# A change to a kernel

A Trainium2 kernel in raw Bass. Each change is traced through the code before it is run; then its result is given, and at the end why.

## The inputs

From the reference program:

~~~python
kernel_name = 'mk_seq_postln_d2_jaxref_r4_c0d7a4'
~~~

The reference program's inputs, by name, type and shape:

~~~text
L0_attn_x: float32 [4, 1024, 256]
L0_attn_Wq: float32 [256, 256]
L0_attn_Wk: float32 [256, 256]
L0_attn_Wv: float32 [256, 256]
L0_attn_Wo: float32 [256, 256]
L0_attn_Wg: float32 [16, 256]
L0_attn_bg: float32 [16]
L0_ffn_router_DE: float32 [256, 8]
L0_ffn_w_in_shared_FD: float32 [512, 256]
L0_ffn_w_out_shared_DF: float32 [256, 512]
L0_ffn_w_swiglu_FD: float32 [512, 256]
L0_ffn_w_in_eDF: float32 [8, 256, 512]
L0_ffn_w_swiglu_eDF: float32 [8, 256, 512]
L0_ffn_w_out_eFD: float32 [8, 512, 256]
L1_attn_Wk: float32 [256, 256]
L1_attn_bk: float32 [256]
L1_attn_Wq: float32 [256, 256]
L1_attn_bq: float32 [256]
L1_attn_Wv: float32 [256, 256]
L1_attn_bv: float32 [256]
L1_attn_Wlr: float32 [256, 1]
L1_attn_blr: float32 [1]
L1_attn_W1: float32 [256, 256]
L1_attn_b1: float32 [256]
L1_attn_W2: float32 [256, 256]
L1_attn_b2: float32 [256]
L1_ffn_W1: float32 [1024, 256]
L1_ffn_b1: float32 [1024]
L1_ffn_W2: float32 [256, 1024]
L1_ffn_b2: float32 [256]
~~~

## The kernel

This version passes the check below. Parts that the changes do not touch are left out, as marked.

~~~python
from contextlib import ExitStack
import concourse.bass as bass
from concourse import mybir
F32 = mybir.dt.float32
F32R = mybir.dt.float32r
BF16 = mybir.dt.bfloat16
I32 = mybir.dt.int32
U32 = mybir.dt.uint32
ALU = mybir.AluOpType
ACT = mybir.ActivationFunctionType
AX = mybir.AxisListType
P = 128
B, S, D = 4, 1024, 256
NTOK = B * S
NT = NTOK // P
NC = S // P
G = D // P
# ... lines 18 to 46 left out
def build_attention(nc, io, mem):
    X, XT, ident = mem["X"], mem["XT"], mem["ident"]
    with ExitStack() as c2:
        def sb(name, shape, dt=F32):
            return c2.enter_context(nc.sbuf_tensor("a_" + name, shape, dt))
# ... lines 52 to 82 left out
        mv = [sb(f"mv{p}", [P, B, 2]) for p in range(2)]
        nmean = sb("nmean", [P, B])
        shift = [sb(f"shift{p}", [P, B]) for p in range(2)]
        rstd = [sb(f"rstd{p}", [P, B]) for p in range(2)]
        nt, na = sb("nt", [P, B]), sb("na", [P, B])
# ... lines 88 to 101 left out
        o_ready, res_done, bn_done, ag_done, nw = (sem(k) for k in ("o_ready", "res_done", "bn_done", "ag_done", "nw"))
        sh_done, xn_done, xnt_ready, xnt_read, r_ready, r_read = (
            sem(k) for k in ("sh_done", "xn_done", "xnt_ready", "xnt_read", "r_ready", "r_read"))
# ... lines 105 to 109 left out
        with nc.Block() as block:
            @block.sync
            def _(sp):
# ... lines 113 to 143 left out
                def residual_in(T):
                    sp.dma_start(X[:, 4 * T:4 * T + 4, :], io["x"][:, T * P:(T + 1) * P, :].rearrange("b p d -> p b d")).then_inc(x_in, 16)
# ... lines 146 to 167 left out
            def _(pe):
# ... lines 169 to 220 left out
                def turn_x(j):
                    pe.wait_ge(xn_done, j + 1)
                    pe.wait_ge(v_read, 3 * min(j + 7, NT))
                    if j >= 1:
                        pe.wait_ge(xnt_read, j)
                    for g in range(G):
                        mm = pe.transpose(bV[:, HALF + g * P:HALF + (g + 1) * P], X[:, j, g * P:(g + 1) * P], ident[:, :])
                    mm.then_inc(xnt_ready, 1)
# ... lines 229 to 281 left out
                for n in range(FIRST, LAST):
# ... lines 283 to 305 left out
                    if tile(n - 6):
                        turn_x(n - 6)
# ... lines 308 to 312 left out
            def _(act):
                def project(Q):
# ... lines 315 to 318 left out
                    act.activation(nb[:, :], bQ[:, :], ACT.Relu, scale=-s).then_inc(n_done, 1)
                    act.activation(rb[Q % 2][:, :], bQ[:, :], ACT.Relu, scale=s).then_inc(qk_read, 1)
                    act.wait_ge(n_done, Q + 1)
                    act.activation(eb[Q % 2][:, :], nb[:, :], ACT.Exp, scale=-1.0).then_inc(qk_read, 1)
                def gates(T):
# ... lines 324 to 327 left out
                    act.activation(gT[T % 2][:, :], bY[:, Z0:Z0 + P], ACT.Sigmoid, bias=bg[:, 0:1]).then_inc(sig_done, 1)
                def values(j):
# ... lines 330 to 334 left out
                    for e in range(2):
                        act.activation(vz[j % 2][:, e, :, 16 * e:16 * e + 16], bV[:, 0:D].rearrange("p (x e c) -> p x e c", x=8, e=2)[:, :, e, :],
                                       ACT.Copy).then_inc(v_read, 1)
                    act.activation(vp[j % 2][:, :], bV[:, 0:D], ACT.Copy).then_inc(v_read, 1)
                def masked_q(j):
# ... lines 340 to 343 left out
                    for e in range(2):
                        act.activation(qm[j % 2][:, :, e, :], qk[T % 2][:, 0, :, b * P:(b + 1) * P], ACT.Copy, scale=hmask[:, e:e + 1]).then_inc(qm_done, 1)
                def keep_x(j):
                    act.wait_ge(xnt_ready, j + 1)
                    act.activation(XT[:, :, j * P:(j + 1) * P], bV[:, HALF:HALF + D].rearrange("p (g t) -> p g t", g=G), ACT.Copy).then_inc(xnt_read, 1)
                def score(j):
                    act.wait_ge(r_ready, j + 1)
                    act.activation(mem["score"][:, j, :], bY[:, R0:R0 + E8], ACT.Copy).then_inc(r_read, 1)
                def normalize(j):
                    T, b = divmod(j, 4)
                    act.wait_ge(sh_done, T + 1)
                    act.activation(X[:, j, :], X[:, j, :], ACT.Identity, bias=shift[T % 2][:, b:b + 1], scale=rstd[T % 2][:, b:b + 1]).then_inc(xn_done, 1)
                def y_out(j):
# ... lines 357 to 359 left out
                    act.activation(yT[j % 2][:, :, :].rearrange("p g t -> p (g t)"), bY[:, 0:D], ACT.Copy).then_inc(yt_done, 1)
# ... lines 361 to 387 left out
            def _(v):
                for t in vz:
                    v.memset(t[:, :, :, :], 0.0)
                v.memset(nt[:, :], 0.0).then_inc(mem["begun"], 1)
# ... lines 392 to 452 left out
                def residual(j):
# ... lines 454 to 457 left out
                    v.tensor_tensor(X[:, j, :], bK[:, 0:D], X[:, j, :], ALU.add).then_inc(res_done, 1)
# ... lines 459 to 461 left out
                    v.bn_stats(stat[:, :], X[:, j, :]).then_inc(bn_done, 1)
                    v.wait_ge(bn_done, j + 1)
                    if T >= 2 and b == 0:
                        v.wait_ge(sh_done, T - 1)
                    v.bn_aggr(mv[T % 2][:, b, :], stat[:, :]).then_inc(ag_done, 1)
# ... lines 467 to 484 left out
            def _(pool):
# ... lines 486 to 496 left out
                def spread(T):
                    n = SP_OPS * T
                    def link(ins):
                        nonlocal n
                        n += 1
                        ins.then_inc(nw, 1)
                        pool.wait_ge(nw, n)
                    pool.wait_ge(ag_done, 4 * (T + 1))
                    if T >= 2:
                        pool.wait_ge(xn_done, 4 * (T - 1))
                    y = rstd[T % 2][:, :]
                    link(pool.tensor_scalar(nt[:, :], mv[T % 2][:, :, 1], 1.0, EPS, ALU.mult, ALU.add))
                    link(pool.tensor_scalar(y.bitcast(I32), nt[:, :].bitcast(I32), -0.5, float(0x5F3759DF), ALU.mult, ALU.add))
                    for _ in range(3):
                        link(pool.tensor_tensor(na[:, :], y, y, ALU.mult))
                        link(pool.tensor_tensor(na[:, :], na[:, :], nt[:, :], ALU.mult))
                        link(pool.tensor_scalar(na[:, :], na[:, :], -0.5, 1.5, ALU.mult, ALU.add))
                        link(pool.tensor_tensor(y, na[:, :], y, ALU.mult))
                    link(pool.tensor_scalar(nmean[:, :], mv[T % 2][:, :, 0], -1.0, 0.0, ALU.mult, ALU.add))
                    pool.tensor_tensor(shift[T % 2][:, :], nmean[:, :], y, ALU.mult).then_inc(sh_done, 1)
                    pool.wait_ge(sh_done, T + 1)
# ... lines 518 to 524 left out
def build_shared_and_routes(nc, io, mem):
    X, XT, Win_s, Wsw_s, Wout = mem["X"], mem["XT"], mem["Win_s"], mem["Wsw_s"], mem["Wout"]
    FC, RING = F // P, 6
    with ExitStack() as c2:
        def sb(name, shape, dt=F32):
            return c2.enter_context(nc.sbuf_tensor("r_" + name, shape, dt))
# ... lines 531 to 569 left out
        with nc.Block() as block:
# ... lines 571 to 580 left out
            def _(pe):
                def up(i):
                    q, f = divmod(i, FC)
                    wait(pe, silu_done, i - 1)
                    for g in range(G):
                        mm = pe.matmul(bA[i % 2][:, :], Win_s[:, g, f * P:(f + 1) * P], XT[:, g, q * 512:(q + 1) * 512], start=(g == 0), stop=(g == G - 1))
                    mm.then_inc(mid_ready, 1)
                    wait(pe, h_done, i - 1)
                    for g in range(G):
                        mm = pe.matmul(bB[i % 2][:, :], Wsw_s[:, g, f * P:(f + 1) * P], XT[:, g, q * 512:(q + 1) * 512], start=(g == 0), stop=(g == G - 1))
                    mm.then_inc(sw_ready, 1)
                def down(q):
                    pe.wait_ge(h_done, FC * (q + 1))
                    if q == 0:
                        pe.wait_ge(ws_in, 16)
                    for k in range(4):
                        wait(pe, o_read, 2 * (q - 1) + k // 2 + 1)
                        for f in range(FC):
                            mm = pe.matmul(bO[k // 2][:, (k % 2) * D:(k % 2 + 1) * D], hT[:, (FC * q + f) % RING, k * P:(k + 1) * P], Wout[:, E8, f, :],
                                           start=(f == 0), stop=(f == FC - 1))
                        if k % 2 == 1:
                            mm.then_inc(o_ready, 1)
# ... lines 603 to 607 left out
                for i in range(NB * FC + 2):
                    if i < NB * FC:
                        up(i)
                    if i == 4:
                        count()
                    if i >= FC and i % FC == 1:
                        down(i // FC - 1)
            @block.scalar
            def _(act):
                for i in range(NB * FC):
# ... lines 618 to 624 left out
            def _(v):
# ... lines 626 to 637 left out
                def residual(q):
                    v.wait_ge(row_ready, 8 * (q + 1))
                    for k in range(2):
                        v.wait_ge(o_ready, 2 * q + k + 1)
                        xk = X[:, 4 * q + 2 * k:4 * q + 2 * k + 2, :].rearrange("p t d -> p (t d)")
                        v.tensor_tensor(xk, bO[k][:, :], xk, ALU.add).then_inc(o_read, 1)
                def dispatch(t):
                    p = t % RB
                    for k in range(2):
                        if t >= RB:
                            v.wait_ge(sent[p][k], 16 * (t // RB))
                        v.tensor_scalar(row[p][k][:, :], X[:, t, :], gate[:, t, k:k + 1], None, ALU.mult).then_inc(row_ready, 1)
                        v.tensor_copy(rix[p][k][:, :], mem["slot"][:, k, t:t + 1]).then_inc(rix_ready, 1)
                def top(lo, hi):
                    for t in range(lo, hi):
                        v.max(mem["topv"][:, t, :], mem["score"][:, t, :]).then_inc(mx_done, 1)
                def index(lo, hi):
                    for t in range(lo, hi):
# ... lines 656 to 683 left out
                link(v.tensor_tensor(base[:, :], ends[:, :], tiles[:, :], ALU.subtract))
                link(v.tensor_scalar(base[:, :], base[:, :], float(P), None, ALU.mult))
                link(v.tensor_tensor(off[:, :, :], incl[:, :, :], total[:, :, :], ALU.subtract))
                link(v.tensor_tensor(off[:, :, :], off[:, :, :], bR[:, 0:NT * E8].rearrange("p (t e) -> p t e", e=E8), ALU.add))
                link(v.tensor_tensor(off[:, :, :], off[:, :, :], base[:, :].unsqueeze(1).to_broadcast([P, NT, E8]), ALU.add))
                for k in range(2):
                    link(v.tensor_tensor(total[:, :, :], pick[k][:, :, :], off[:, :, :], ALU.mult))
                    link(v.tensor_reduce(slot_f[:, :], total[:, :, :], AX.X, ALU.add))
# ... lines 692 to 699 left out
                link(v.tensor_reduce(exf[:, :], cmp[:, :, :], AX.X, ALU.add))
# ... lines 701 to 704 left out
                for i in range(2 * FC, NB * FC + 2):
                    if i < NB * FC:
# ... lines 707 to 712 left out
                residual(NB - 1)
                v.wait_ge(o_read, 2 * NB)
# ... lines 715 to 726 left out
def build_expert_tiles(nc, mem, name_, count, shared, before={}, each={}, after={}):
    X, ident, Win, Wsw, Wout = mem["X"], mem["ident"], mem["Win"], mem["Wsw"], mem["Wout"]
    with ExitStack() as c2:
        def sb(name, shape, dt=F32):
            return c2.enter_context(nc.sbuf_tensor(name_ + name, shape, dt))
# ... lines 732 to 741 left out
        bX, bA, bB, bH, bO = bank("bX"), bank("bA"), bank("bB"), bank("bH"), bank("bO")
# ... lines 743 to 749 left out
        with nc.Block() as block:
            @block.sync
            def _(sp):
                if "sp" in before:
                    before["sp"](sp)
                def body(n, m, turn):
                    if has_(n, 0):
                        p = m % 2
                        wait(sp, xt_ready, n - 1)
                        src = X[:, bass.ds(n, 1), :].rearrange("p o d -> p (o d)") if shared else mem["rows"][bass.ds(n * P, P), :]
# ... lines 760 to 770 left out
            def _(pe):
# ... lines 772 to 783 left out
                def body(n, m, turn):
                    if m == 0:
                        held.clear()
                    if has_(n, 2):
                        pe.wait_ge(h_done, n - 1)
                        wait(pe, ht_read, n - 2)
                        for j in range(4):
                            mm = pe.transpose(bH[:, j * P:(j + 1) * P], h[:, j * P:(j + 1) * P], ident[:, :])
# ... lines 792 to 822 left out
            def _(act):
                if "act" in before:
                    before["act"](act)
                def body(n, m, turn):
                    if has_(n, 0):
                        act.wait_ge(xt_ready, n + 1)
                        wait(act, sw_ready, n - 1)
                        act.activation(xT[m % 2][:, :, :].rearrange("p g t -> p (g t)"), bX[:, 0:D], ACT.Copy).then_inc(xt_read, 1)
# ... lines 831 to 834 left out
                    if has_(n, 2) and not shared:
# ... lines 836 to 838 left out
                        act.activation(yo[m % 2][:, :], bO[:, 0:D], ACT.Copy).then_inc(o_read, 1)
                run(act, body)
            @block.vector
            def _(v):
                if "v" in before:
                    before["v"](v)
                def body(n, m, turn):
                    if has_(n, 2):
                        v.wait_ge(ht_ready, n - 1)
                        wait(v, o_ready, n - 2)
                        v.tensor_copy(hT[:, :], bH[:, :]).then_inc(ht_read, 1)
# ... lines 850 to 856 left out
                    if has_(n, 2) and shared:
                        v.wait_ge(o_ready, n - 1)
                        xj = X[:, bass.ds(n - 2, 1), :].rearrange("p o d -> p (o d)")
# ... lines 860 to 869 left out
NB = NTOK // 512
# ... lines 871 to 875 left out
def build_memory(nc, io, mem):
    X, XT, ident, slot = mem["X"], mem["XT"], mem["ident"], mem["slot"]
    with ExitStack() as c2:
        def sb(name, shape, dt=F32):
            return c2.enter_context(nc.sbuf_tensor("m_" + name, shape, dt))
# ... lines 881 to 889 left out
        bias = sb("bias", [P, 4, G])
# ... lines 891 to 893 left out
        stat, mv = sb("stat", [P, 4, 6]), sb("mv", [P, 4, 2])
        nt, na = sb("nt", [P, 4]), sb("na", [P, 4])
        rstd = [sb(f"rstd{p}", [P, 4]) for p in range(2)]
        shift = [sb(f"shift{p}", [P, 4]) for p in range(2)]
# ... lines 898 to 914 left out
        add1, add2, bn_done, ag_done, nw, sh_done = (sem(k) for k in ("add1", "add2", "bn_done", "ag_done", "nw", "sh_done"))
        xn_done, tx_ready, xt_read = sem("xn_done"), sem("tx_ready"), sem("xt_read")
# ... lines 917 to 929 left out
        with nc.Block() as block:
            @block.sync
            def _(sp):
                for dst, name in ((Wk, "m_Wk"), (Wv, "m_Wv"), (W1, "m_W1")):
                    sp.dma_start(dst[:, :, :], io[name].rearrange("(g p) n -> p g n", p=P)).then_inc(w_in, 16)
                sp.dma_start(bias[:, :, :], io["m_bias"]).then_inc(w_in, 16)
# ... lines 936 to 943 left out
            def _(pe):
                def tokens(q):
                    return lambda i: XT[:, i, q * 512:(q + 1) * 512]
                def turn_x(q):
                    if q >= 2:
                        pe.wait_ge(td1_read, 2 * (q - 1))
                    b = pair(q - 1, TX)
                    for k in range(4):
                        pe.wait_ge(xn_done, 4 * q + k + 1)
                        for g in range(G):
                            mm = pe.transpose(b[g][:, k * P:(k + 1) * P], X[:, 4 * q + k, g * P:(g + 1) * P], ident[:, :])
                    mm.then_inc(tx_ready, 1)
# ... lines 956 to 973 left out
                def second(q):
                    if q >= 1:
                        pe.wait_ge(td2_read, 2 * q)
                    pe.wait_ge(h1_done, 2 * (q + 1))
                    plane(pe, pair(q, Z2), W2, lambda i: h1[:, i, :]).then_inc(z2_ready, 1)
                def back(q):
                    if q + 1 < NB:
# ... lines 981 to 996 left out
                def turn_dz2(q):
                    if q + 1 < NB:
# ... lines 999 to 1024 left out
                turn_x(0)
# ... lines 1026 to 1034 left out
                for q in range(NB - 1):
                    second(q)
# ... lines 1037 to 1039 left out
                    turn_x(q + 1)
# ... lines 1041 to 1050 left out
                q = NB - 1
                second(q)
# ... lines 1053 to 1055 left out
                pe.wait_ge(th0_read, 2 * NB)
                queries(0, pair(q, KEY))
                pe.wait_ge(td1_read, 2 * (NB - 1))
# ... lines 1059 to 1061 left out
                pe.wait_ge(th1_read, 2 * NB)
# ... lines 1063 to 1066 left out
                pe.wait_ge(td2_read, 2 * NB)
# ... lines 1068 to 1072 left out
            def _(act):
                def normalize(q):
                    act.wait_ge(sh_done, q + 1)
                    for k in range(4):
                        act.activation(X[:, 4 * q + k, :], X[:, 4 * q + k, :], ACT.Identity, bias=shift[q % 2][:, k:k + 1],
                                       scale=rstd[q % 2][:, k:k + 1]).then_inc(xn_done, 1)
                def keep_x(q):
                    act.wait_ge(tx_ready, q + 1)
                    for g in range(G):
                        act.activation(XT[:, g, q * 512:(q + 1) * 512], pair(q - 1, TX)[g][:, :], ACT.Copy).then_inc(xt_read, 1)
                def keys(q):
# ... lines 1084 to 1086 left out
                    for g in range(G):
                        act.activation(h0[:, g, :], pair(q - 1, KEY)[g][:, :], ACT.Identity, bias=bias[:, 0, g:g + 1]).then_inc(k_read, 1)
                def targets(q):
# ... lines 1090 to 1092 left out
                    for g in range(G):
                        act.activation(vb[:, g, :], pair(q - 1, VAL)[g][:, :], ACT.Identity, bias=bias[:, 1, g:g + 1]).then_inc(v_read, 1)
                def rates(q):
# ... lines 1096 to 1098 left out
                    act.activation(alr[:, :], pair(q - 1, LR)[0][:, :], ACT.Sigmoid, bias=blr[:, 0:1]).then_inc(lr_read, 1)
                def first(q):
# ... lines 1101 to 1103 left out
                    for g in range(G):
                        act.activation(s1[:, g, :], pair(q - 1, Z1)[g][:, :], ACT.Sigmoid, bias=bias[:, 2, g:g + 1]).then_inc(s1_done, 1)
                def second(q):
                    act.wait_ge(z2_ready, q + 1)
                    if q >= 1:
                        act.wait_ge(dv2_done, 2 * q)
                    for g in range(G):
                        act.activation(s2[:, g, :], pair(q, Z2)[g][:, :], ACT.Sigmoid, bias=bias[:, 3, g:g + 1]).then_inc(s2_done, 1)
                def keep(name, b, read):
                    for k in range(2):
                        act.activation(tok[name][:, 2 * k:2 * k + 2, :].rearrange("p t d -> p (t d)"), b[k][:, :], ACT.Copy).then_inc(read, 1)
# ... lines 1115 to 1126 left out
                def queries(j, b):
                    act.wait_ge(q_ready, j + 1)
                    for g in range(G):
                        act.activation(XT[:, g, j * 512:(j + 1) * 512], b[g][:, :], ACT.Identity, bias=bq[:, g:g + 1]).then_inc(q_read, 1)
# ... lines 1131 to 1138 left out
                for q in range(NB - 1):
                    second(q)
# ... lines 1141 to 1148 left out
                    if q + 2 < NB:
                        normalize(q + 2)
                    keep_dz1(q)
                q = NB - 1
                act.wait_ge(wx_in, 16 * 4)
                second(q)
# ... lines 1155 to 1164 left out
            def _(v):
                def combine(q):
                    p, turn = q % 2, q // 2 + 1
                    x4 = X[:, 4 * q:4 * q + 4, :].rearrange("p t d -> p (t d)")
# ... lines 1169 to 1176 left out
                    for k in range(4):
                        v.bn_stats(stat[:, k, :], X[:, 4 * q + k, :]).then_inc(bn_done, 1)
                    v.wait_ge(bn_done, 4 * (q + 1))
                    if q >= 1:
                        v.wait_ge(sh_done, q)
                    for k in range(4):
                        v.bn_aggr(mv[:, k, :], stat[:, k, :]).then_inc(ag_done, 1)
                def scales(q):
                    v.wait_ge(ag_done, 4 * (q + 1))
                    if q >= 2:
                        v.wait_ge(xn_done, 4 * (q - 1))
                    rsqrt_group(v, nw, 12 * q, mv[:, :, 1], nt[:, :], na[:, :], rstd[q % 2][:, :])
                    v.wait_ge(nw, 12 * (q + 1))
                    v.scalar_tensor_tensor(out=shift[q % 2][:, :], in0=mv[:, :, 0], scalar=-1.0, in1=rstd[q % 2][:, :],
                                           op0=ALU.mult, op1=ALU.mult).then_inc(sh_done, 1)
                def first(q):
                    b = pair(q - 1, Z1)
                    for g in range(G):
# ... lines 1195 to 1197 left out
                        v.scalar_tensor_tensor(out=sl1[:, g, :], in0=b[g][:, :], scalar=bias[:, 2, g:g + 1], in1=s1[:, g, :],
# ... lines 1199 to 1211 left out
                    for g in range(G):
                        v.wait_ge(w1_done, 2 * q + g + 1)
                        v.tensor_tensor(dv1[:, g, :], s1[:, g, :], dv1[:, g, :], ALU.subtract).then_inc(dv1_done, 1)
                    v.wait_ge(v_read, 2 * (q + 1))
                    v.wait_ge(h1_done, 2 * (q + 1))
                    for g in range(G):
                        v.tensor_tensor(u[:, g, :], h1[:, g, :], vb[:, g, :], ALU.subtract).then_inc(u0_done, 1)
                def second(q):
                    b = pair(q, Z2)
                    for g in range(G):
                        v.wait_ge(s2_done, 2 * q + g + 1)
                        if q >= 1:
                            v.wait_ge(dv2_done, 2 * q)
                        v.scalar_tensor_tensor(out=sl2[:, g, :], in0=b[g][:, :], scalar=bias[:, 3, g:g + 1], in1=s2[:, g, :],
                                               op0=ALU.add, op1=ALU.mult).then_inc(sl2_done, 1)
                    for g in range(G):
                        v.wait_ge(sl2_done, 2 * q + g + 1)
                        v.wait_ge(u0_done, 2 * q + g + 1)
                        v.tensor_tensor(u[:, g, :], u[:, g, :], sl2[:, g, :], ALU.add).then_inc(u_done, 1)
                    v.wait_ge(lr_read, q + 1)
                    for g in range(G):
                        v.wait_ge(u_done, 2 * q + g + 1)
                        v.scalar_tensor_tensor(out=u[:, g, :], in0=u[:, g, :], scalar=CNST, in1=alr[:, :], op0=ALU.mult, op1=ALU.mult).then_inc(dp_done, 1)
                    if q >= 1:
                        v.wait_ge(dz2_done, 2 * q)
                    for g in range(G):
                        v.scalar_tensor_tensor(out=dv2[:, g, :], in0=s2[:, g, :], scalar=-1.0, in1=sl2[:, g, :],
                                               op0=ALU.add, op1=ALU.mult).then_inc(w2_done, 1)
                    for g in range(G):
                        v.wait_ge(w2_done, 2 * q + g + 1)
                        v.tensor_tensor(dv2[:, g, :], s2[:, g, :], dv2[:, g, :], ALU.subtract).then_inc(dv2_done, 1)
                    if q >= 1:
                        v.wait_ge(td2_ready, q)
                        v.wait_ge(bsum_done, q)
                    for g in range(G):
                        v.wait_ge(dv2_done, 2 * q + g + 1)
                        v.wait_ge(dp_done, 2 * q + g + 1)
                        v.tensor_tensor_reduce(dz2[:, g, :], u[:, g, :], dv2[:, g, :], 1.0, 0.0, ALU.mult, ALU.add,
                                               btmp[:, 2 + g:3 + g]).then_inc(dz2_done, 1)
# ... lines 1251 to 1273 left out
                scales(0)
                v.wait_ge(tern_in, 32)
                for k in range(2):
                    v.tensor_reduce(sums[:, k:k + 1], raw[k], AX.X, ALU.add, apply_absolute_value=True).then_inc(sums_done, 1)
# ... lines 1278 to 1282 left out
                scales(1)
                first(0)
                for q in range(NB):
                    second(q)
                    if q + 2 < NB:
                        combine(q + 2)
                        scales(q + 2)
                    back(q)
                    if q + 1 < NB:
# ... lines 1292 to 1305 left out
                v.wait_ge(bsum_done, NB)
                adamw(mem["bn"][:, :, :].rearrange("p k g -> p (k g)"), bias[:, 2:4, :].rearrange("p k g -> p (k g)"), bsum[:, :])
                v.wait_ge(g2_ready, NB)
                adamw(mem["W2n"][:, :, :].rearrange("p g d -> p (g d)"), W2[:, :, :].rearrange("p g d -> p (g d)"), gW[1][:, :])
                v.wait_ge(g1_ready, NB)
                adamw(mem["W1n"][:, :, :].rearrange("p g d -> p (g d)"), W1[:, :, :].rearrange("p g d -> p (g d)"), gW[0][:, :])
            @block.gpsimd
            def _(pool):
# ... lines 1314 to 1334 left out
                for q in range(5, NB):
                    fetch(q)
                pool.wait_ge(tern, 6)
def build_read_and_mlp(nc, io, mem, out):
    X, XT, ident, W1n, W2n, bn = mem["X"], mem["XT"], mem["ident"], mem["W1n"], mem["W2n"], mem["bn"]
    W1r, W2r = mem["ternary"]
    FC, AHEAD = 4 * D // P, 5
    with ExitStack() as c2:
        def sb(name, shape, dt=F32):
            return c2.enter_context(nc.sbuf_tensor("q_" + name, shape, dt))
        def sem(name):
            return c2.enter_context(nc.semaphore("q_" + name))
        def bank(name):
            return c2.enter_context(nc.psum_tensor("q_" + name, [P, 512], F32))
        Wq, bq = sb("Wq", [P, G, D]), sb("bq", [P, G])
        b1, b2 = sb("b1", [P, FC]), sb("b2", [P, D])
        h1, h2, s1, s2, sl, sm = (sb(k, [P, G, 512]) for k in ("h1", "h2", "s1", "s2", "sl", "sm"))
        xr = sb("xr", [P, 2, G, 512], F32R)
# ... lines 1353 to 1359 stand in the diff
        z2_ready, s2_done, sl2_done, h2_done, th_ready, res_done = (sem(k) for k in ("z2_ready", "s2_done", "sl2_done", "h2_done", "th_ready", "res_done"))
        tx_ready, hi_done, lo_done, u_ready, h_read, hl_done = (sem(k) for k in ("tx_ready", "hi_done", "lo_done", "u_ready", "h_read", "hl_done"))
        o_ready, b_done, out_done = sem("o_ready"), sem("b_done"), sem("out_done")
        bn1_done, ag1_done, bn2_done, ag2_done, nw, sh_done, xn_done, yn_done, y_out = (
            sem(k) for k in ("bn1_done", "ag1_done", "bn2_done", "ag2_done", "nw", "sh_done", "xn_done", "yn_done", "y_out"))
        def block_of(q):
            return 0 <= q < NB
        with nc.Block() as block:
            @block.sync
            def _(sp):
                sp.dma_start(Wq[:, :, :], io["m_Wq"].rearrange("(g p) n -> p g n", p=P)).then_inc(wq_in, 16)
# ... lines 1371 to 1373 left out
                for q in range(NB - 1):
                    sp.wait_ge(yn_done, 4 * (q + 1))
                    sp.dma_start(out[:, q * P:(q + 1) * P, :].rearrange("b p d -> p b d"), X[:, 4 * q:4 * q + 4, :]).then_inc(y_out, 16)
                q = NB - 1
                for k in range(4):
                    sp.wait_ge(yn_done, 4 * q + k + 1)
                    sp.dma_start(out[k, q * P:(q + 1) * P, :], X[:, 4 * q + k, :]).then_inc(y_out, 16)
                sp.wait_ge(y_out, 16 * (NB - 1 + 4))
            @block.tensor
            def _(pe):
                def first(q):
                    if q >= AHEAD:
                        pe.wait_ge(q_read, 2 * (q + 1 - AHEAD))
                    if q >= 2:
                        pe.wait_ge(lo_done, 2 * (q - 1))
                    plane(pe, RA, W1n, lambda i: XT[:, i, q * 512:(q + 1) * 512]).then_inc(z1_ready, 1)
                def second(q):
                    if q >= 1:
                        pe.wait_ge(res_done, 2 * q)
                    pe.wait_ge(h1_done, 2 * (q + 1))
                    plane(pe, RB, W2n, lambda i: h1[:, i, :]).then_inc(z2_ready, 1)
# ... lines 1395 to 1398 left out
                def turn_h(q):
                    pe.wait_ge(h2_done, 2 * (q + 1))
                    for k in range(4):
                        for g in range(G):
                            mm = pe.transpose(RB[k // 2][:, (k % 2) * D + g * P:(k % 2) * D + (g + 1) * P], h2[:, g, k * P:(k + 1) * P], ident[:, :])
                        if k % 2 == 1:
                            mm.then_inc(th_ready, 1)
                def turn_x(q):
                    if q + 1 < NB:
                        pe.wait_ge(sl1_done, 2 * (q + 2))
                    else:
                        pe.wait_ge(lo_done, 2 * q)
                    for k in range(4):
                        pe.wait_ge(xn_done, 4 * q + k + 1)
                        for g in range(G):
                            mm = pe.transpose(RA[g][:, k * P:(k + 1) * P], X[:, 4 * q + k, g * P:(g + 1) * P], ident[:, :])
                    mm.then_inc(tx_ready, 1)
                def up(q, f):
                    if f == 0:
                        pe.wait_ge(hi_done, 2 * (q + 1))
                        pe.wait_ge(lo_done, 2 * (q + 1))
                        if q == 0:
                            pe.wait_ge(q_read, 2 * (NB - AHEAD))
                    n = FC * q + f
                    if n >= 2:
                        pe.wait_ge(h_read, n - 1)
                    for g in range(G):
                        for part in range(2):
                            mm = pe.matmul(bH[f % 2][:, :], W1r[:, g, f * P:(f + 1) * P], xr[:, part, g, :],
                                           start=(g == 0 and part == 0), stop=(g == G - 1 and part == 1))
                    mm.then_inc(u_ready, 1)
                def down(q, f):
                    pe.wait_ge(hl_done, FC * q + f + 1)
                    if f == 0 and q >= 1:
                        pe.wait_ge(out_done, 2 * q)
                    for k in range(4):
                        for part in range(2):
                            mm = pe.matmul(bO[k // 2][:, (k % 2) * D:(k % 2 + 1) * D], hr[:, part, f % 4, k * P:(k + 1) * P], W2r[:, f, :],
# ... lines 1437 to 1443 stand in the diff
                    if q == 0:
                        queries(5, bH)
# ... lines 1446 to 1458 stand in the diff
                        queries(6, bO)
                    if block_of(t):
                        down(t, 2)
# ... lines 1462 to 1479 stand in the diff
                    act.wait_ge(z1_ready, q + 1)
                    if q >= 1:
                        act.wait_ge(sl1_done, 2 * q)
                    for g in range(G):
                        act.activation(s1[:, g, :], RA[g][:, :], ACT.Sigmoid, bias=bn[:, 0, g:g + 1]).then_inc(s1_done, 1)
                def second(q):
                    act.wait_ge(z2_ready, q + 1)
                    if q >= 1:
                        act.wait_ge(sl2_done, 2 * q)
                    for g in range(G):
                        act.activation(s2[:, g, :], RB[g][:, :], ACT.Sigmoid, bias=bn[:, 1, g:g + 1]).then_inc(s2_done, 1)
                def queries(q, n, b):
                    act.wait_ge(q_ready, n + 1)
                    for g in range(G):
                        act.activation(XT[:, g, q * 512:(q + 1) * 512], b[g][:, :], ACT.Identity, bias=bq[:, g:g + 1]).then_inc(q_read, 1)
                def x_hi(q):
                    act.wait_ge(tx_ready, q + 1)
                    for g in range(G):
                        act.activation(xr[:, 0, g, :], RA[g][:, :], ACT.Copy).then_inc(hi_done, 1)
                def hidden(q, f):
                    n = FC * q + f
                    act.wait_ge(u_ready, n + 1)
                    if n >= 2:
                        act.wait_ge(hl_done, n - 1)
                    act.activation(hf[f % 2][:, :], bH[f % 2][:, :], ACT.Relu, bias=b1[:, f:f + 1])
                    act.activation(hr[:, 0, f % 4, :], bH[f % 2][:, :], ACT.Relu, bias=b1[:, f:f + 1]).then_inc(h_read, 1)
# ... lines 1506 to 1519 stand in the diff
                    if q == 0:
                        act.wait_ge(wq_in, 32)
# ... lines 1522 to 1534 stand in the diff
                        queries(6, 1, bO)
# ... lines 1536 to 1545 stand in the diff
                    if q >= 1:
                        v.wait_ge(h1_done, 2 * q)
                    for g in range(G):
                        v.wait_ge(s1_done, 2 * q + g + 1)
                        v.scalar_tensor_tensor(out=sl[:, g, :], in0=RA[g][:, :], scalar=bn[:, 0, g:g + 1], in1=s1[:, g, :],
                                               op0=ALU.add, op1=ALU.mult).then_inc(sl1_done, 1)
                    if q >= 1:
                        v.wait_ge(h2_done, 2 * q)
                        v.wait_ge(z2_ready, q)
                    if q >= AHEAD:
                        v.wait_ge(q_read, 2 * (q + 1 - AHEAD))
# ... lines 1557 to 1559 left out
                def second(q):
                    for g in range(G):
                        v.wait_ge(s2_done, 2 * q + g + 1)
                        v.scalar_tensor_tensor(out=sm[:, g, :], in0=RB[g][:, :], scalar=bn[:, 1, g:g + 1], in1=s2[:, g, :],
                                               op0=ALU.add, op1=ALU.mult).then_inc(sl2_done, 1)
                    if q >= 1:
                        v.wait_ge(th_ready, 2 * q)
                    for g in range(G):
                        v.wait_ge(sl2_done, 2 * q + g + 1)
                        v.tensor_tensor(h2[:, g, :], h1[:, g, :], sm[:, g, :], ALU.add).then_inc(h2_done, 1)
                def residual(q):
                    for k in range(2):
                        v.wait_ge(th_ready, 2 * q + k + 1)
                        xk = X[:, 4 * q + 2 * k:4 * q + 2 * k + 2, :].rearrange("p o d -> p (o d)")
                        v.tensor_tensor(xk, RB[k][:, :], xk, ALU.add).then_inc(res_done, 1)
                def add_out(q):
                    for k in range(2):
                        v.wait_ge(o_ready, 2 * q + k + 1)
                        v.wait_ge(b_done, q + 1)
                        xk = X[:, 4 * q + 2 * k:4 * q + 2 * k + 2, :].rearrange("p o d -> p (o d)")
                        v.tensor_tensor(xk, bO[k][:, :], xk, ALU.add).then_inc(out_done, 1)
                def add_b2(q):
                    if q == 0:
                        v.wait_ge(b_in, 32)
                    v.wait_ge(tx_ready, q + 1)
                    v.tensor_tensor(X[:, 4 * q:4 * q + 4, :], X[:, 4 * q:4 * q + 4, :], b2[:, :].unsqueeze(1).to_broadcast([P, 4, D]),
                                    ALU.add).then_inc(b_done, 1)
                def x_lo(q):
                    for g in range(G):
                        v.wait_ge(hi_done, 2 * q + g + 1)
                        v.tensor_tensor(xr[:, 1, g, :], RA[g][:, :], xr[:, 0, g, :], ALU.subtract).then_inc(lo_done, 1)
                def stats(q, base, src, bn_done, ag_done):
                    v.wait_ge(src, 2 * (q + 1))
                    if q >= 1:
                        v.wait_ge(ag_done, 4 * q)
                    for k in range(4):
                        v.bn_stats(stat[:, base + k, :], X[:, 4 * q + k, :]).then_inc(bn_done, 1)
                    v.wait_ge(bn_done, 4 * (q + 1))
                def gather_stats(q, base, ag_done):
# ... lines 1599 to 1642 stand in the diff
                    for f in range(FC):
                        pool.wait_ge(h_read, FC * q + f + 1)
                        pool.tensor_tensor(hr[:, 1, f % 4, :], hf[f % 2][:, :], hr[:, 0, f % 4, :], ALU.subtract).then_inc(hl_done, 1)
                pool.wait_ge(hl_done, FC * NB)
def rsqrt_group(v, sem, base, var, t, a, y):
    step = 0
    def link(ins):
        nonlocal step
        step += 1
        ins.then_inc(sem, 1)
        if step < 12:
            v.wait_ge(sem, base + step)
    link(v.tensor_scalar(t, var, EPS, None, ALU.add))
    link(v.tensor_scalar(a.bitcast(I32), t.bitcast(I32), 1, None, ALU.arith_shift_right))
    link(v.tensor_scalar(y.bitcast(I32), a.bitcast(I32), -1.0, float(0x5F3759DF), ALU.mult, ALU.add))
    for _ in range(3):
        link(v.tensor_tensor(a, y, y, ALU.mult))
        link(v.scalar_tensor_tensor(out=a, in0=a, scalar=-0.5, in1=t, op0=ALU.mult, op1=ALU.mult))
        link(v.scalar_tensor_tensor(out=y, in0=a, scalar=1.5, in1=y, op0=ALU.add, op1=ALU.mult))
# ... lines 1662 to 1671 left out
def build(nc, io, out):
    with ExitStack() as ctx:
        def sb(name, shape, dt=F32):
            return ctx.enter_context(nc.sbuf_tensor(name, shape, dt))
        mem = {
            "X": sb("X", [P, NT, D]),
# ... lines 1678 to 1688 left out
        mem["begun"] = ctx.enter_context(nc.semaphore("begun"))
        experts = ctx.enter_context(ExitStack())
        mem["Win_s"] = experts.enter_context(nc.sbuf_tensor("Win_s", [P, G, F], F32))
        mem["Wsw_s"] = experts.enter_context(nc.sbuf_tensor("Wsw_s", [P, G, F], F32))
        build_attention(nc, io, mem)
        mem["Win"] = experts.enter_context(nc.sbuf_tensor("Win", [P, E8, G, F], F32))
        mem["Wsw"] = experts.enter_context(nc.sbuf_tensor("Wsw", [P, E8, G, F], F32))
        mem["Wout"] = experts.enter_context(nc.sbuf_tensor("Wout", [P, E8 + 1, 4, D], F32))
# ... lines 1697 to 1700 left out
        mem["ternary"] = sb("W1r", [P, G, 4 * D], F32R), sb("W2r", [P, 4 * D // P, D], F32R)
# ... lines 1702 to 1753 left out
~~~

## The check

Each version is built for the chip and then run in the instruction-level simulator with its race detector on. The run must end, and the outputs must be finite and agree with the reference within bounds. A version can fail by a data race, a semaphore race, a deadlock, NaN or inf, wrong values, a read of memory that it has not written, or a refusal by the build. The simulator fills memory that was never written with NaN and refuses most reads of bytes that still belong to an earlier tile. The race detector takes semaphore waits and drains, with what follows from them, as order. Queue order serves between TensorE's matmuls and transposes, except in the row-tile case below; on another engine it does not order a compute instruction's write after an earlier compute instruction's read, whatever the distance. It also counts as data races, when nothing orders them, two engines on one PSUM bank and 32-partition quadrant, reads included; two matmuls from different row tiles of one tiling mode into one bank and quadrant; and two Pool instructions in which different Q7 cores both read or both write the same 16 partitions, the cores being counted from each operand's start partition. A wait on an engine's compute instruction covers its earlier compute instructions. Most reads of SBUF or PSUM bytes last written under another tensor's name are refused, padding included.

## Change 1, to the kernel above

~~~diff
--- before.py
+++ after.py
@@ -1353,7 +1353,8 @@
         hr = sb("hr", [P, 2, 4, 512], F32R)
         hf = [sb(f"hf{k}", [P, 512]) for k in range(2)]
         stat, mv = sb("stat", [P, 8, 6]), sb("mv", [P, 8, 2])
-        nt, na, rstd, shift = sb("nt", [P, 8]), sb("na", [P, 8]), sb("rstd", [P, 8]), sb("shift", [P, 8])
+        nt, na = sb("nt", [P, 8]), sb("na", [P, 8])
+        rstd, shift = [sb(f"rstd{p}", [P, 8]) for p in range(2)], [sb(f"shift{p}", [P, 8]) for p in range(2)]
         RA, RB, bH, bO = ([bank(f"{k}0"), bank(f"{k}1")] for k in ("RA", "RB", "bH", "bO"))
         wq_in, b_in = sem("wq_in"), sem("b_in")
         q_ready, q_read, z1_ready, s1_done, sl1_done, h1_done = (sem(k) for k in ("q_ready", "q_read", "z1_ready", "s1_done", "sl1_done", "h1_done"))
@@ -1437,7 +1438,7 @@
                                            start=(f == 0 and part == 0 and k % 2 == 0), stop=(f == FC - 1 and part == 1), skip_group_check=True)
                         if f == FC - 1 and k % 2 == 1:
                             mm.then_inc(o_ready, 1)
-                for q in range(NB + 2):
+                for q in range(NB + 3):
                     t = q - 2
                     if block_of(q):
                         first(q)
@@ -1446,13 +1447,18 @@
                     if q == 1:
                         pe.wait_ge(q_read, 2)
                         queries(7, bH)
+                    if block_of(q - 3):
+                        down(q - 3, 6)
+                        down(q - 3, 7)
                     if block_of(t):
                         up(t, 0)
                         up(t, 1)
                         up(t, 2)
+                        up(t, 3)
                         down(t, 0)
-                        up(t, 3)
                         down(t, 1)
+                    if block_of(q - 1):
+                        turn_x(q - 1)
                     if block_of(q):
                         second(q)
                     if q == 0:
@@ -1462,18 +1468,13 @@
                         up(t, 4)
                         down(t, 3)
                         up(t, 5)
+                    if block_of(q):
+                        turn_h(q)
+                    if block_of(t):
                         down(t, 4)
                         up(t, 6)
                         down(t, 5)
                         up(t, 7)
-                    if block_of(q - 1):
-                        turn_x(q - 1)
-                    if block_of(t):
-                        down(t, 6)
-                    if block_of(q):
-                        turn_h(q)
-                    if block_of(t):
-                        down(t, 7)
             @block.scalar
             def _(act):
                 def first(q):
@@ -1506,14 +1507,15 @@
                 def normalize(q):
                     act.wait_ge(sh_done, q + 1)
                     for k in range(4):
-                        act.activation(X[:, 4 * q + k, :], X[:, 4 * q + k, :], ACT.Identity, bias=shift[:, k:k + 1],
-                                       scale=rstd[:, k:k + 1]).then_inc(xn_done, 1)
-                def finish(q):
-                    act.wait_ge(sh_done, q + 3)
-                    for k in range(4):
-                        act.activation(X[:, 4 * q + k, :], X[:, 4 * q + k, :], ACT.Identity, bias=shift[:, 4 + k:5 + k],
-                                       scale=rstd[:, 4 + k:5 + k]).then_inc(yn_done, 1)
-                for q in range(NB + 3):
+                        act.activation(X[:, 4 * q + k, :], X[:, 4 * q + k, :], ACT.Identity, bias=shift[q % 2][:, k:k + 1],
+                                       scale=rstd[q % 2][:, k:k + 1]).then_inc(xn_done, 1)
+                def finish(q, lo, hi):
+                    act.wait_ge(sh_done, q + 4)
+                    p = (q + 3) % 2
+                    for k in range(lo, hi):
+                        act.activation(X[:, 4 * q + k, :], X[:, 4 * q + k, :], ACT.Identity, bias=shift[p][:, 4 + k:5 + k],
+                                       scale=rstd[p][:, 4 + k:5 + k]).then_inc(yn_done, 1)
+                for q in range(NB + 4):
                     t = q - 2
                     if block_of(q):
                         first(q)
@@ -1522,13 +1524,20 @@
                         queries(5, 0, bH)
                     if q == 1:
                         queries(7, 2, bH)
+                    if block_of(q - 4):
+                        finish(q - 4, 0, 2)
                     if block_of(t):
                         if t == 0:
                             act.wait_ge(b_in, 32)
-                        for f in range(4):
-                            hidden(t, f)
+                        hidden(t, 0)
+                        hidden(t, 1)
                     if block_of(q - 1):
                         normalize(q - 1)
+                    if block_of(t):
+                        hidden(t, 2)
+                        hidden(t, 3)
+                    if block_of(q - 1):
+                        x_hi(q - 1)
                     if block_of(q):
                         second(q)
                     if q == 0:
@@ -1536,10 +1545,8 @@
                     if block_of(t):
                         for f in range(4, FC):
                             hidden(t, f)
-                    if block_of(q - 1):
-                        x_hi(q - 1)
-                    if block_of(q - 3):
-                        finish(q - 3)
+                    if block_of(q - 4):
+                        finish(q - 4, 2, 4)
             @block.vector
             def _(v):
                 def first(q):
@@ -1599,44 +1606,42 @@
                     for k in range(4):
                         v.bn_aggr(mv[:, base + k, :], stat[:, base + k, :]).then_inc(ag_done, 1)
                 def scales(q):
-                    lo = 0 if block_of(q - 1) else 4
+                    lo = 0 if block_of(q) else 4
                     hi = 8 if block_of(q - 3) else 4
-                    if block_of(q - 1):
-                        v.wait_ge(ag1_done, 4 * q)
+                    r, d = rstd[q % 2][:, lo:hi], shift[q % 2][:, lo:hi]
+                    if block_of(q):
+                        v.wait_ge(ag1_done, 4 * (q + 1))
                     if block_of(q - 3):
                         v.wait_ge(ag2_done, 4 * (q - 2))
                     if block_of(q - 2):
                         v.wait_ge(xn_done, 4 * (q - 1))
-                    if block_of(q - 4):
-                        v.wait_ge(yn_done, 4 * (q - 3))
-                    rsqrt_group(v, nw, 12 * (q - 1), mv[:, lo:hi, 1], nt[:, lo:hi], na[:, lo:hi], rstd[:, lo:hi])
-                    v.wait_ge(nw, 12 * q)
-                    v.scalar_tensor_tensor(out=shift[:, lo:hi], in0=mv[:, lo:hi, 0], scalar=-1.0, in1=rstd[:, lo:hi],
+                    if block_of(q - 5):
+                        v.wait_ge(yn_done, 4 * (q - 4))
+                    rsqrt_group(v, nw, 12 * q, mv[:, lo:hi, 1], nt[:, lo:hi], na[:, lo:hi], r)
+                    v.wait_ge(nw, 12 * (q + 1))
+                    v.scalar_tensor_tensor(out=d, in0=mv[:, lo:hi, 0], scalar=-1.0, in1=r,
                                            op0=ALU.mult, op1=ALU.mult).then_inc(sh_done, 1)
                 for q in range(NB + 3):
                     if block_of(q):
                         first(q)
                     if block_of(q - 3):
-                        if q >= 4:
-                            v.wait_ge(sh_done, q - 1)
+                        add_out(q - 3)
                         stats(q - 3, 4, out_done, bn2_done, ag2_done)
+                        v.wait_ge(sh_done, q)
                         gather_stats(q - 3, 4, ag2_done)
-                    if q >= 1:
-                        scales(q)
                     if block_of(q - 2):
                         add_b2(q - 2)
-                    if block_of(q):
-                        second(q)
                     if block_of(q - 1):
                         x_lo(q - 1)
                     if block_of(q):
+                        second(q)
                         residual(q)
                         stats(q, 0, res_done, bn1_done, ag1_done)
                         if q >= 1:
                             v.wait_ge(sh_done, q)
                         gather_stats(q, 0, ag1_done)
-                    if block_of(q - 2):
-                        add_out(q - 2)
+                    if block_of(q) or block_of(q - 3):
+                        scales(q)
             @block.gpsimd
             def _(pool):
                 for q in range(NB):
~~~

### Trace

1. The diff, hunk by hunk. Here NB = 4096 // 512 = 8, FC = 8, AHEAD = 5.
 - 1353: `rstd` and `shift` become two [P, 8] SBUF buffers each, indexed by parity.
 - 1437: the PE loop runs to q = 10 instead of 9.
 - 1446: PE gains `down(q - 3, 6)` and `down(q - 3, 7)`; `up(t, 3)` moves before `down(t, 0)`; `turn_x(q - 1)` (bank pair RA, `tx_ready`) moves before `second(q)`.
 - 1462: `turn_h(q)` (RB) moves after `up(t, 5)`; the late `turn_x`, `down(t, 6)` and `down(t, 7)` go.
 - 1506: `normalize` and `finish` use the parity buffers; `finish` takes `lo, hi` and waits `sh_done` q + 4; the ACT loop reaches q = 11.
 - 1522: ACT does `hidden` 0 and 1, `normalize`, `hidden` 2 and 3, `x_hi(q - 1)`, `second(q)`, `hidden` 4 to 7; `finish` is split in two.
 - 1599: `scales(q)` moves to the end of the trip and serves block q; `add_out(q - 3)` moves to the front of the next trip.

2. Do the `sh_done` and `nw` counts agree? `scales(q)` runs for q = 0 to 10, because `block_of(q) or block_of(q - 3)` holds on each. Each call adds 12 to `nw`, from base `12 * q`, and one to `sh_done`, which becomes q + 1. `normalize(0)` waits 1, met by `scales(0)`. `finish(0, ...)` waits 4, met by `scales(3)`, where hi = 8. `finish(7, ...)` waits 11, met by `scales(10)`. The parity is `(q + 3) % 2`, matching the producer. The counts are consistent.

3. Are the parity buffers overwritten early? `scales(q)` writes buffer q % 2, last used by `scales(q - 2)`. Its readers are `normalize(q - 2)`, covered by `v.wait_ge(xn_done, 4 * (q - 1))`, and `finish(q - 5)`, covered by `v.wait_ge(yn_done, 4 * (q - 4))`. At q = 5 the latter waits 4, which is all of `finish(0)`. Columns lo:hi are written under the same name before their readers' waits pass. Both reuses are covered.

4. Is the four-slot `hr` ring safe under the new PE order? `hidden(t, f)` writes slot f % 4 after `act.wait_ge(u_ready, n + 1)`. The order at trip q is `down(q-3,6)`, `down(q-3,7)`, then `up(t,0)` to `up(t,3)`, so slots 0 to 3 have been read for the previous block. Next, `up(t,4)` follows `down(t,0)`, `up(t,5)` follows `down(t,1)`, `up(t,6)` follows `down(t,2)` and `up(t,7)` follows `down(t,3)`. The Trainium skill states that matmuls start and complete in program order, so `u_ready` carries those reads.

5. Banks. For RA, `first(q)` waits `lo_done` 2(q-1), so `x_lo(q-2)` has finished reading; `turn_x(q-1)` waits `sl1_done` 2(q+1), which is `first(q)` on Vector and, through `s1_done`, the sigmoid. At q = 8 it takes the `lo_done` 14 branch. For bO, `down(t, 0)` waits `out_done` 2t, now produced by `add_out(q - 3)` at the front of trip q. For RB, `turn_h(q)` waits `h2_done`, and `second(q)` waits `res_done`. No bank is left open.

6. Is there a cycle of waits? Trip q = 2, t = 0: PE `up(0,0)` needs `lo_done` 2, from Vector trip 1. `down(0,1)` needs `hl_done` 2, from `hidden(0,1)`, which ACT issues before `normalize(1)`. `turn_x(1)` needs `sl1_done` 6 and `xn_done` 8, both reachable (`sh_done` 2 came from `scales(1)`). ACT `x_hi(1)` needs `tx_ready` 2, then ACT `second(2)` needs PE `second(2)`, which needs `res_done` 4 from trip 1. PE `up(0,5)` needs `h_read` 4, from `hidden(0,3)`, ahead of `x_hi` on ACT. `turn_h(2)` then needs Vector `second(2)`, which runs after `x_lo(1)`. At q = 3, `add_out(0)` needs `down(0,7)`, fed by `hidden(0,7)` of trip 2. At q = 10, `down(7,7)` feeds `add_out(7)`, and `scales(10)` frees ACT at q = 11. Every wait is met.

7. `x_hi(q - 1)` now runs before the last half of block t = q - 2. Which line protects `xr`? It is a single buffer, `xr = sb("xr", [P, 2, G, 512], F32R)`; the 2 is hi/lo, not a block parity. `up` reads `xr[:, part, g, :]` for every f from 0 to 7, with no block index. `x_hi` writes `xr[:, 0, g, :]` after only `act.wait_ge(tx_ready, q + 1)`, and `x_lo` writes `xr[:, 1, g, :]` after `hi_done`.

8. Before the change, `turn_x(q - 1)` was issued after `up(t, 7)`, so `tx_ready` also said that all eight `up`s of block t had read `xr`. Now PE trip 2 is: `first(2)`, `up(0,0)` to `up(0,3)`, `down(0,0)`, `down(0,1)`, `turn_x(1)`, `second(2)`, `down(0,2)`, `up(0,4)`, `down(0,3)`, `up(0,5)`, `turn_h(2)`, `down(0,4)`, `up(0,6)`, `down(0,5)`, `up(0,7)`. When `tx_ready` reaches 2, only four of the eight `up`s are covered.

9. Could another wait put `x_hi(1)` after `up(0,4)`? ACT has just done `hidden(0,2)` and `hidden(0,3)`, whose strongest PE wait is `u_ready` 4, which is `up(0,3)`. `u_ready` 5 is waited for only in `hidden(0,4)`, later on ACT. So there is no edge from `up(0,4)` to `x_hi(1)`.

10. Could a wait put `up(0,4)` after `x_hi(1)` instead? `up(0,4)` waits `h_read` 3, which is `hidden(0,2)`; `down(0,2)` waits `hl_done` 3; PE `second(2)` waits `res_done` 4 and `h1_done` 6. ACT issues `hidden(0,2)` before `x_hi(1)`, and Vector reaches `first(2)` before `x_lo(1)`. `up(0,5)` adds only `h_read` 4. Neither direction is ordered, so the ACT write and the PE read of the same `xr` bytes race, and `x_lo(1)` on the lo part does too.

11. `up(0,6)` and `up(0,7)` follow `turn_h(2)`, which waits `h2_done` 6. Vector `second(2)` comes after `x_lo(1)`, so these two are ordered after the overwrite and read block 1's rows for block 0. That is a certain value error, but it comes later than the race on `up(0,4)`.

12. Weighing. The new statistics buffers, the `hr` ring, the banks and the counts hold. The single `xr` is overwritten for block q - 1 while block q - 2 still has four `up`s to run. At q = 2 the accesses of `x_hi(1)` and `up(0,4)` are unordered on any schedule, so the race detector should report a data race first; wrong values would follow without it.

Verdict before the run: it fails with a data race (chance of passing: 3 in 100).

### Result

The version failed with a data race.

~~~text
RaceCondition: Single-core race (core 0)
READ(q_xr) without proper synchronization with prior op WRITE(q_xr) which is Activation instruction #870, but this READ is only synchronized with Activation instructions through #867.
Prior Instruction I-11096 : ACT Activation wait:S[q_tx_ready]>=2 out=[dt.float32r@q_xr_set:[[2048, 128], [1, 512]]] in=[dt.float32@q_RA0_set:[[512, 128], [1, 512]], 0, 1, 0] func=ActivationFunctionType.Copy  update:S[q_hi_done]++1
Current Instruction I-9978 :  PE Matmult wait:S[q_h_read]>=3 out=[dt.float32@q_bH0_set:[[512, 128], [1, 512]]] in=[dt.float32r@q_xr_set:[[2048, 128], [1, 512]], dt.float32r@W1r_set+512:[[2048, 128], [1, 128]]] start_tensor_calc=True stop_tensor_calc=False tile_size=(128, 128) tile_position=(0, 0) 
~~~

## Trying a fix

Steps 7 to 10 found this fault: Activation #870, waiting `q_tx_ready`>=2, is the first write of `x_hi(1)`; the PE read waiting `q_h_read`>=3 is `up(0, 4)`. The new order needs two live blocks, so `xr` needs a buffer per block parity, for both parts.

~~~diff
--- before.py
+++ after.py
@@ -1350,5 +1350,5 @@
         b1, b2 = sb("b1", [P, FC]), sb("b2", [P, D])
         h1, h2, s1, s2, sl, sm = (sb(k, [P, G, 512]) for k in ("h1", "h2", "s1", "s2", "sl", "sm"))
-        xr = sb("xr", [P, 2, G, 512], F32R)
+        xr = [sb(f"xr{p}", [P, 2, G, 512], F32R) for p in range(2)]
         hr = sb("hr", [P, 2, 4, 512], F32R)
         hf = [sb(f"hf{k}", [P, 512]) for k in range(2)]
@@ -1426,5 +1426,5 @@
                     for g in range(G):
                         for part in range(2):
-                            mm = pe.matmul(bH[f % 2][:, :], W1r[:, g, f * P:(f + 1) * P], xr[:, part, g, :],
+                            mm = pe.matmul(bH[f % 2][:, :], W1r[:, g, f * P:(f + 1) * P], xr[q % 2][:, part, g, :],
                                            start=(g == 0 and part == 0), stop=(g == G - 1 and part == 1))
                     mm.then_inc(u_ready, 1)
@@ -1497,5 +1497,5 @@
                     act.wait_ge(tx_ready, q + 1)
                     for g in range(G):
-                        act.activation(xr[:, 0, g, :], RA[g][:, :], ACT.Copy).then_inc(hi_done, 1)
+                        act.activation(xr[q % 2][:, 0, g, :], RA[g][:, :], ACT.Copy).then_inc(hi_done, 1)
                 def hidden(q, f):
                     n = FC * q + f
@@ -1595,5 +1595,5 @@
                     for g in range(G):
                         v.wait_ge(hi_done, 2 * q + g + 1)
-                        v.tensor_tensor(xr[:, 1, g, :], RA[g][:, :], xr[:, 0, g, :], ALU.subtract).then_inc(lo_done, 1)
+                        v.tensor_tensor(xr[q % 2][:, 1, g, :], RA[g][:, :], xr[q % 2][:, 0, g, :], ALU.subtract).then_inc(lo_done, 1)
                 def stats(q, base, src, bn_done, ag_done):
                     v.wait_ge(src, 2 * (q + 1))
~~~

`x_hi(q)` now reuses the buffer of block q - 2. Its `tx_ready` wait covers `turn_x(q)`, which PE issues in trip q + 1, after all eight `up` calls of block q - 2 in trip q. No wait is added, so no new deadlock arises. The second buffer costs 8 KiB per partition; the printed tensors suggest room, but left-out allocations could refuse it. A second hidden race is the other risk, smaller after a recount of banks and rings. Chance of passing: 86 in 100.

The patched version passed the check.

The run confirms that two `xr` buffers indexed by block parity remove the race; the patched version was not run on a chip. The patch cures the fault: it adds no wait and gives up no part of the change, only 8 KiB per partition. That this fits beside the left-out allocations was a guess, which the build bore out. The hunks were tested only together.

## Why change 1 failed

The deciding rule comes from the message: a read must be synchronized with the prior write. The starting kernel has the same `xr` lines. There `turn_x(q - 1)` stood after `up(t, 7)`, so `tx_ready` protected them.

A chip would be harmed (not run): the Trainium skill's overview calls unsynced concurrent access a real hazard. From the code, `up(0, 6)` and `up(0, 7)` would use block 1's rows.

The trace in hindsight. The forecast before the first run was right. Steps 7 to 10 decided it.

One phrase in step 6 is loose: "`hl_done` 2, from `hidden(0,1)`" leaves out a link. Pool increments `hl_done`, in its `subtract` after `h_read` 2; the wait is still met.

Step 5's "No bank is left open" left `bH` unexamined. The `queries` calls that steps 5 and 6 pass over have their PE body in left-out lines. The patched version keeps these schedules and waits, which settles both doubts for the simulator.

Step 11's second fault, the certain overwrite before `up(0, 6)`, is correct by the code; the patched version lacks it, since block 1 goes to `xr[1]`.

To carry over. When a reorder moves the producer of a semaphore earlier on its queue, list the accesses that its increment used to cover, and check each buffer whose reuse relies on that semaphore, directly or through later waits.
